# Splitting the cross-attention denominator additions between GpSimd and VectorE by turn instead of by tile parity, with one progress semaphore

A Trainium2 kernel in raw Bass, reviewed for correctness before it was run.

## The reference

~~~python
import numpy as np
import jax
import jax.numpy as jnp
def _softmax(x, axis=-1):
    return jax.nn.softmax(x, axis=axis)
def _gelu(x):
    return jax.nn.gelu(x, approximate=True)
def _silu(x):
    return jax.nn.silu(x)
def _sigmoid(x):
    return jax.nn.sigmoid(x)
def _layernorm(x, axis=-1, eps=1e-05):
    m = jnp.mean(x, axis=axis, keepdims=True)
    v = jnp.var(x, axis=axis, keepdims=True)
    return (x - m) / jnp.sqrt(v + eps)
def _scatter_add(tgt, idx, src, axis=0):
    return tgt.at[idx].add(src)
def _segment_sum(src, seg, n):
    return jax.ops.segment_sum(src, seg, n)
kernel_name = 'mk_decoder_postln_d1_seqx_r4_3b62a7'
def setup_inputs(seed: int=0):
    np.random.seed(seed)
    _w = jnp.asarray
    def _rec_inputs():
        import jax
        import jax.numpy as jnp
        _rk = jax.random.key(seed)
        x = 7.22e-05 + 1 * jax.random.normal(jax.random.fold_in(_rk, 1), (16, 256, 512), jnp.float32)
        _lenS = 256 - jax.random.randint(jax.random.fold_in(_rk, 7), (16,), 0, max(1, 256 // 4) + 1, jnp.int32)
        _lenS2 = 256 - jax.random.randint(jax.random.fold_in(_rk, 8), (16,), 0, max(1, 256 // 4) + 1, jnp.int32)
        _ctx_2048P = jax.random.normal(jax.random.fold_in(_rk, 11), (16, 16, 512), jnp.float32)
        _ctx_2048c = jax.random.dirichlet(jax.random.fold_in(_rk, 511), 0.3 * jnp.ones((16,), jnp.float32), (16, 256))
        _ctx_2048t = jnp.einsum('bsk,bkd->bsd', _ctx_2048c, _ctx_2048P)
        _ctx_2048t = _ctx_2048t * jax.lax.rsqrt(jnp.mean(jnp.square(_ctx_2048t)) + 1e-12) * 0.953939
        ctx_2048 = 4.13588e-05 + 0.999923 * (_ctx_2048t + 0.3 * jax.random.normal(jax.random.fold_in(_rk, 611), (16, 256, 512), jnp.float32))
        return (x, ctx_2048)
    x, ctx_2048 = _rec_inputs()
    def _L0_attn_setup():
        import jax, jax.numpy as jnp
        import numpy as np
        E = 512
        H = 3
        key = jax.random.key(seed)
        ks = jax.random.split(key, 6)
        B, N = (4, 512)
        x = jax.random.normal(ks[0], (B, N, E), dtype=jnp.float32)
        Wq = jax.random.normal(ks[1], (H, E, E), dtype=jnp.float32) * 0.02
        Wk = jax.random.normal(ks[2], (H, E, E), dtype=jnp.float32) * 0.02
        Wv = jax.random.normal(ks[3], (H, E, E), dtype=jnp.float32) * 0.02
        fc_w = jax.random.normal(ks[4], (E, E), dtype=jnp.float32) * 0.02
        fc_b = jax.random.normal(ks[5], (E,), dtype=jnp.float32) * 0.02
        return {'x': x, 'Wq': Wq, 'Wk': Wk, 'Wv': Wv, 'fc_w': fc_w, 'fc_b': fc_b}
    _L0_attn_all = _L0_attn_setup()
    _L0_attn_in = {k: v for k, v in _L0_attn_all.items() if k in ('Wq', 'Wk', 'Wv', 'fc_w', 'fc_b')}
    del _L0_attn_all
    def _L0_xattn_setup():
        import jax, jax.numpy as jnp
        import numpy as np
        N_HEAD = 8
        key = jax.random.key(seed)
        k1, k2, k3 = jax.random.split(key, 3)
        B, D, L = (4, 256, 512)
        q = jax.random.normal(k1, (B, D, L), dtype=jnp.float32)
        k = jax.random.normal(k2, (B, D, L), dtype=jnp.float32)
        v = jax.random.normal(k3, (B, D, L), dtype=jnp.float32)
        gamma = jnp.ones((), dtype=jnp.float32)
        return {'q': q, 'k': k, 'v': v, 'gamma': gamma}
    _L0_xattn_all = _L0_xattn_setup()
    _L0_xattn_in = {k: v for k, v in _L0_xattn_all.items() if k in ('gamma',)}
    del _L0_xattn_all
    def _L0_ffn_setup():
        import jax, jax.numpy as jnp
        import numpy as np
        D_MODEL = 512
        D_EXPERT = 2048
        EPS = 1e-08
        def ternary_quant(w):
            scale = jnp.mean(jnp.abs(w)) + EPS
            q = jnp.clip(jnp.round(w / scale), -1.0, 1.0) * scale
            return w + jax.lax.stop_gradient(q - w)
        key = jax.random.key(seed)
        k_x, k_up, k_gate, k_down = jax.random.split(key, 4)
        std_in = 1.0 / np.sqrt(D_MODEL)
        std_exp = 1.0 / np.sqrt(D_EXPERT)
        return {'x': jax.random.normal(k_x, (4, 512, D_MODEL), dtype=jnp.float32), 'W_up': jax.random.normal(k_up, (D_EXPERT, D_MODEL), dtype=jnp.float32) * std_in, 'W_gate': jax.random.normal(k_gate, (D_EXPERT, D_MODEL), dtype=jnp.float32) * std_in, 'W_down': jax.random.normal(k_down, (D_MODEL, D_EXPERT), dtype=jnp.float32) * std_exp}
    _L0_ffn_all = _L0_ffn_setup()
    _L0_ffn_in = {k: v for k, v in _L0_ffn_all.items() if k in ('W_up', 'W_gate', 'W_down')}
    del _L0_ffn_all
    return {'x': x, 'ctx_2048': ctx_2048, 'L0_attn_Wq': _L0_attn_in['Wq'], 'L0_attn_Wk': _L0_attn_in['Wk'], 'L0_attn_Wv': _L0_attn_in['Wv'], 'L0_attn_fc_w': _L0_attn_in['fc_w'], 'L0_attn_fc_b': _L0_attn_in['fc_b'], 'L0_xattn_gamma': _L0_xattn_in['gamma'], 'L0_ffn_W_up': _L0_ffn_in['W_up'], 'L0_ffn_W_gate': _L0_ffn_in['W_gate'], 'L0_ffn_W_down': _L0_ffn_in['W_down']}
def reference(x, ctx_2048, L0_attn_Wq, L0_attn_Wk, L0_attn_Wv, L0_attn_fc_w, L0_attn_fc_b, L0_xattn_gamma, L0_ffn_W_up, L0_ffn_W_gate, L0_ffn_W_down):
    import jax
    import jax.numpy as jnp
    def _L0_attn_ref(x, Wq, Wk, Wv, fc_w, fc_b):
        import jax, jax.numpy as jnp
        import numpy as np
        E = 512
        H = 3
        Q = jnp.einsum('bne,hde->hbnd', x, Wq)
        K = jnp.einsum('bne,hde->hbnd', x, Wk)
        V = jnp.einsum('bne,hde->hbnd', x, Wv)
        scale = 1.0 / jnp.sqrt(jnp.float32(E))
        scores = jnp.einsum('hbnd,hbmd->hbnm', Q, K) * scale
        w = jax.nn.softmax(scores, axis=2)
        attn = jnp.einsum('hbnm,hbmd->hbnd', w, V)
        mean = jnp.mean(attn, axis=0)
        return mean @ fc_w.T + fc_b
    def _L0_xattn_ref(q, k, v, gamma):
        import jax, jax.numpy as jnp
        import numpy as np
        N_HEAD = 8
        B, Dq, Lq = q.shape
        Dv, Lk = (v.shape[-2], v.shape[-1])
        h = N_HEAD
        dq = Dq // h
        dv = Dv // h
        qh = q.reshape(B, h, dq, Lq)
        kh = k.reshape(B, h, dq, Lk)
        vh = v.reshape(B, h, dv, Lk)
        scale = 1.0 / jnp.sqrt(jnp.asarray(dq, dtype=q.dtype))
        qk = jnp.einsum('bhdq,bhdl->bhql', qh, kh) * scale
        sm = jax.nn.softmax(qk, axis=-1)
        ret = jnp.einsum('bhql,bhdl->bhdq', sm, vh)
        ret = ret.reshape(B, Dv, Lq)
        return gamma * ret
    def _L0_ffn_ref(x, W_up, W_gate, W_down):
        import jax, jax.numpy as jnp
        import numpy as np
        D_MODEL = 512
        D_EXPERT = 2048
        EPS = 1e-08
        def ternary_quant(w):
            scale = jnp.mean(jnp.abs(w)) + EPS
            q = jnp.clip(jnp.round(w / scale), -1.0, 1.0) * scale
            return w + jax.lax.stop_gradient(q - w)
        wu = ternary_quant(W_up)
        wg = ternary_quant(W_gate)
        wd = ternary_quant(W_down)
        up = jnp.einsum('bsd,ed->bse', x, wu)
        gate = jnp.einsum('bsd,ed->bse', x, wg)
        hidden = jax.nn.silu(up) * gate
        return jnp.einsum('bse,de->bsd', hidden, wd)
    x = _layernorm(x + _L0_attn_ref(x, L0_attn_Wq, L0_attn_Wk, L0_attn_Wv, L0_attn_fc_w, L0_attn_fc_b), axis=-1)
    x = _layernorm(x + _L0_xattn_ref(x, ctx_2048, ctx_2048, L0_xattn_gamma), axis=-1)
    x = _layernorm(x + _L0_ffn_ref(x, L0_ffn_W_up, L0_ffn_W_gate, L0_ffn_W_down), axis=-1)
    return x
_drawn_inputs = setup_inputs
def setup_inputs(seed=0):
    import zlib
    import numpy as np
    out = dict(_drawn_inputs(seed))
    spreads = {}
    factors = {'L0_attn_Wq': 8.0, 'L0_attn_Wk': 8.0, 'L0_attn_Wv': 3.559, 'L0_attn_fc_w': 3.522}
    for name, (base, spread) in spreads.items():
        noise = np.random.default_rng([zlib.crc32(name.encode()), seed]).standard_normal(out[name].shape)
        drawn = base * np.exp(spread * noise) if base else spread * noise
        out[name] = jnp.asarray(drawn.astype(out[name].dtype))
    for name, factor in factors.items():
        out[name] = (out[name] * factor).astype(out[name].dtype)
    return out
~~~

## The kernel before

This version passed the check below.

Parts that the change does not touch are left out, as marked.

~~~python
from contextlib import ExitStack
import concourse.bass as bass
from concourse import mybir
F32 = mybir.dt.float32
F16 = mybir.dt.float16
ACT = mybir.ActivationFunctionType
ALU = mybir.AluOpType
AXX = mybir.AxisListType.X
RMAX = bass.bass_isa.ReduceOp.max
P = 128
EPS_LN = 1e-5
EPS_Q = 1e-8
class Signal:
    def __init__(self, sem, per, by=1):
        self.sem, self.per, self.by = sem, per, by
    def at(self, batch, count):
        return (batch * self.per + count) * self.by
def decoder_layer(nc, x, xT, ctx_n, ctx_t, wq, wk, wv, fcT, fcb, gamma, wu, wg, wd, out):
    B, N, E = x.shape
    H = wq.shape[0]
    F = wu.shape[1]
    KT = E // P
    MT = N // P
    DH = 32
    XH = N // DH
    HG = P // DH
    FT = F // P
    PAIRS = FT // 2
    assert (E, N, XH, PAIRS, H, MT, KT) == (512, 256, 8, 8, 3, 2, 4)
    TOP = 1024.0
    DOWN = 2.0 ** -14
    WTOP = 4096.0
    QS = 64.0
    KTOP = 4096.0
    MROW = 4096.0
    X2S = 32.0
    HS = 2.0 ** -13
    ESC = 1.0 / (DOWN * TOP ** 3 * E ** 0.5)
    ASC = 1.0 / (DOWN * WTOP * H * TOP ** 2)
    XSC = 1.0 / (QS * KTOP * DH ** 0.5)
    DSC = 1.0 / (HS * X2S * X2S)
    BLOCKS = [("G", 0, 0), ("G", 0, 1), ("G", 1, 0), ("G", 1, 1), ("S", 0, 0), ("G", 2, 0), ("G", 2, 1),
              ("S", 1, 0), ("S", 2, 0)] + [("V", h, m) for h in range(H) for m in range(MT)]
    GV = [j for j, b in enumerate(BLOCKS) if b[0] != "S"]
    SB = [j for j, b in enumerate(BLOCKS) if b[0] == "S"]
    NBLK = len(BLOCKS)
    NGV = len(GV)
    TILES = XH * KT
    GT = TILES // MT
    XT = (12, 14)
    S1_TURN = 12
    s1_of = {j: range(GT * j // S1_TURN, GT * (j + 1) // S1_TURN) if j < S1_TURN
             else range(*((0, 0) if j == S1_TURN else (GT + 2 * (j - S1_TURN) - 2, GT + 2 * (j - S1_TURN))))
             for j in range(NBLK)}
    S1_BLOCKS = s1_of[NBLK - 1].stop
    S1_SLOTS = (TILES - S1_BLOCKS) // HG
    assert S1_BLOCKS + HG * S1_SLOTS == TILES and S1_SLOTS < KT
    with ExitStack() as ctx:
        def sb(name, shape, dt):
            return ctx.enter_context(nc.sbuf_tensor(name, shape, dt))
        def signal(name, per, by=1):
            return Signal(ctx.enter_context(nc.semaphore(name)), per, by)
        bank = {n: ctx.enter_context(nc.psum_tensor("bank_" + n, [P, 512], F32))
                for n in ("L0", "L1", "S0", "S1", "U", "G", "O", "T")}
        L = [bank["L0"], bank["L1"]]
        S = [bank["S0"], bank["S1"]]
        BANK = ([bank["U"], bank["G"]] + L) * 4
        BANK = BANK[:NBLK] + [L[1], L[0]]
        T16 = bank["T"][:, :].bitcast(F16)
        def s1_tiles(i, j):
            if isinstance(i, int) and i == 1:
                late = NBLK - S1_BLOCKS // 2
                return range(2 * (j - late), 2 * (j - late + 1)) if j >= late else range(0)
            return s1_of[j]
        def s1_banks(t, ffn):
            return S if t < S1_BLOCKS else [S[1]] if ffn else L + [S[1]]
        def s1_bank(t, ffn):
            banks = s1_banks(t, ffn)
            return banks[(t if t < S1_BLOCKS else t - S1_BLOCKS) % len(banks)]
        def s2_banks(ffn):
            return [S[0]] if ffn else [S[0], bank["U"], bank["G"]]
        A = sb("score_matrix", [P, 2, H, KT, E], F16)
        Bm = sb("value_matrix", [P, 2, H, KT, E], F16)
# ... lines 84 to 103 left out
        Pe_too = work_c[:, 6144:8192].rearrange("p (v e) -> p v e", v=HG)
        Psum = work_c[:, 2048:4096].rearrange("p (v e) -> p v e", v=HG)
        x2 = work_c[:, 4096:5120].rearrange("p (m e) -> p m e", m=MT)
        x2T = work_c[:, 5120:6144].bitcast(F16).rearrange("p (s k n) -> p s k n", s=2, k=KT)
# ... lines 108 to 116 left out
        eps = sb("eps", [P, MT], F32)
        nm = sb("neg_max_rows", [GT, MT, 2, P], F16)
        xmx = sb("cross_max", [P, TILES], F32)
        cm = sb("col_max", [P, H, MT], F32)
        nb = sb("exp_bias", [P, H, MT], F32)
# ... lines 122 to 181 left out
        x1_rdy = signal("x1_rdy", 1)
        q_hi = signal("q_hi", 1)
        q_lo = signal("q_lo", 1)
        q_st = [signal(f"q_st{g}", 3 * HG, 16) for g in range(MT)]
        c_ld = signal("c_ld", 1, 16)
        am_c_rdy = signal("am_c_rdy", 1)
        amr_c_rdy = signal("amr_c_rdy", 1)
        cs_step = signal("cs_step", 3)
        k_hi = signal("k_hi", 1)
        k_lo = signal("k_lo", 1)
        k_st = [signal(f"k_st{g}", 3 * HG, 16) for g in range(MT)]
        ct_ld = signal("ct_ld", 1, 16)
        xsc_rdy = signal("xsc_rdy", 1)
        s1_mm = signal("s1_mm", TILES)
        s1_max = signal("s1_max", TILES)
        nt_mm = signal("nt_mm", MT)
        nm_hi = signal("nm_hi", MT)
        nm_lo = signal("nm_lo", MT)
        nm_st = signal("nm_st", 2 * MT, 16)
        s2_mm = signal("s2_mm", TILES)
        s2_exp = signal("s2_exp", TILES)
        p_add = [signal(f"p_add{k}", TILES // 2) for k in range(2)]
        pv_mm = signal("pv_mm", 8)
        den_mm = signal("den_mm", MT)
        den_inv = signal("den_inv", 2 * MT)
        o_read = signal("o_read", MT)
        x1_copy = signal("x1_copy", 1)
        y2_rdy = signal("y2_rdy", MT)
        x2_rdy = signal("x2_rdy", 1)
        x2_hi = signal("x2_hi", 1)
        x2_lo = signal("x2_lo", 1)
        xt_mm = signal("xt_mm", 2)
        xt_ev = signal("xt_ev", 2)
        u_mm = signal("u_mm", PAIRS)
        g_mm = signal("g_mm", PAIRS)
        th_rdy = signal("th_rdy", PAIRS)
        t_rdy = signal("t_rdy", PAIRS)
        p_rdy = signal("p_rdy", PAIRS)
        h_hi = signal("h_hi", PAIRS)
        h_lo = signal("h_lo", PAIRS)
        dn_mm = signal("dn_mm", PAIRS)
        y3_rdy = signal("y3_rdy", MT)
        out_rdy = signal("out_rdy", 1)
        out_st = signal("out_st", 1, 16)
        ln_st = [signal(f"ln_st{r}", MT) for r in range(3)]
        ln_ag = [signal(f"ln_ag{r}", MT) for r in range(3)]
        ln_ve = [signal(f"ln_ve{r}", 1) for r in range(3)]
        ln_rs = [signal(f"ln_rs{r}", 1) for r in range(3)]
        block = ctx.enter_context(nc.Block())
        pause, pause_x, pause_c = (sc[:, n:n + 1] for n in (18, 19, 20))
        def run_stages(eng, stage_of):
            flags = lambda i: (i < B, 1 <= i <= B, 2 <= i <= B + 1, i + 1 < B, i >= 3)
            for i in range(3):
                stage_of(i, *flags(i))
            with eng.Fori(3, B - 1) as i:
                stage_of(i, *flags(3))
            for i in range(B - 1, B + 3):
                stage_of(i, *flags(i))
        def exp_tiles(u, ffn):
            return Pe if ffn or u % 2 == 0 else Pe_too
        def add_tile(eng, ops, b, n, ffn):
            v = n % HG
            tiles = exp_tiles(n // HG, ffn)
            added = p_add[n % 2]
            eng.wait_ge(s2_exp.sem, s2_exp.at(b, n + 1))
            if n % GT < HG:
                if v < 2:
                    eng.wait_ge(den_mm.sem, den_mm.at(b, n // GT))
                ops.tensor_tensor(Psum[:, v, :], tiles[:, v, :], ones[:, 0:1].to_broadcast([P, E]),
                                  ALU.mult).then_inc(added.sem, 1)
            else:
                eng.wait_ge(added.sem, added.at(b, (n - HG) // 2 + 1))
                ops.tensor_tensor(Psum[:, v, :], Psum[:, v, :], tiles[:, v, :], ALU.add).then_inc(added.sem, 1)
        SEQ = [(wq, 0), (wk, 0), (wq, 1), (wk, 1), (wq, 2), (wk, 2), (fcT, None), (wv, 0), (wv, 1), (wv, 2)]
        SLOT = [0, 1, 2, 3, 4, 0, 1, 2, 3, 4]
        whole_loads = lambda n: SLOT[2:n + 1].count(SLOT[n])
        SLOT_READ = {5: KT, 6: KT, 7: 2 * KT, 8: 2 * KT, 9: 3 * KT}
        B_SPLIT = (2, 3, 4)
        F_SUM = (7, 18)
        ring_of = lambda n: ring[SLOT[n]]
        @block.sync
        def _(sp):
            def load_w(n):
                w, h = SEQ[n]
                src = (w[h] if h is not None else w).rearrange("(k p) e -> p k e", p=P)
                if n in SLOT_READ:
                    sp.wait_ge(ab_mm.sem, ab_mm.at(0, SLOT_READ[n]))
                sp.dma_start(ring_of(n)[:, :].rearrange("p (k e) -> p k e", k=KT), src).then_inc(
                    w_ld[SLOT[n]].sem, 16)
            def load_f(m, c):
                src = [wu, wg, wd][m].rearrange("(k p) f -> p k f", p=P)
                sp.wait_ge(quant.sem, quant.at(0, 4 * (m - 1) + c + 1)) if m else None
                if m < 2:
                    sp.dma_start(stg[:, c, :], src[:, c, :]).then_inc(f_ld[c].sem, 16)
                else:
                    sp.dma_start(stg[:, c, :].rearrange("p (k e) -> p k e", e=E),
                                 src[:, 4 * c:4 * c + 4, :]).then_inc(f_ld[c].sem, 16)
# ... lines 279 to 296 left out
            def stages(i, att, cross, ffn, nxt, last_out):
# ... lines 298 to 329 left out
                if att:
                    for grp in range(MT):
                        if cross:
                            sp.wait_ge(s2_mm.sem, s2_mm.at(b, GT * (grp + 1)))
                        for src, dst, order, done, rdy in ((ksplit, Kst, (0, 0, 1), k_st[grp], k_lo),
                                                           (hl, Qst, (0, 1, 0), q_st[grp], q_lo)):
# ... lines 336 to 344 left out
        def _(pool):
# ... lines 346 to 355 left out
            def all_max(rdy, done, dst, src, b, k=1):
                pool.wait_ge(rdy.sem, rdy.at(b, k))
                if not isinstance(b, int):
                    g.tensor_tensor(pause_c if rdy is am_c_rdy else pause_x, mhalf[:, 0:1], mhalf[:, 0:1],
                                    ALU.add)
                g.partition_all_reduce(dst, src, P, RMAX).then_inc(done.sem, 1)
            def rstd_of(r, b):
                pool.wait_ge(ln_ag[r].sem, ln_ag[r].at(b, MT))
                g.tensor_tensor(ve[r][:, :], mv[r][:, :, 1], eps[:, :], ALU.add).then_inc(ln_ve[r].sem, 1)
                pool.wait_ge(ln_ve[r].sem, ln_ve[r].at(b, 1))
                g.tensor_tensor(rstd[r][:, :], ve[r][:, :], mhalf[:, :], ALU.pow).then_inc(ln_rs[r].sem, 1)
# ... lines 367 to 371 left out
            pool.wait_ge(krow.sem, krow.at(0, 1))
            pool.wait_ge(small_ld.sem, small_ld.at(0, 2))
            def stages(i, att, cross, ffn, nxt, last_out):
                b, f = i - 1, i - 2
                if last_out:
                    rstd_of(2, i - 3)
                if ffn:
                    rstd_of(1, f)
                if att:
                    all_max(am_c_rdy, amr_c_rdy, amr_c, am_c, i)
                    pool.wait_ge(xn_ld.sem, xn_ld.at(i, 1))
                    g.tensor_tensor(xn[:, :, :], xn[:, :, :],
                                    fcb_b[:, :].rearrange("p (a e) -> p a e", a=1).to_broadcast([P, MT, E]),
                                    ALU.add).then_inc(xb_rdy.sem, 1)
                if nxt and not cross:
                    all_max(am_x_rdy, amr_x_rdy, amr_x, am_x, i + 1)
                for u in range(8):
                    if u == 2 and att:
                        rstd_of(0, i)
                    if u == 5 and nxt and cross:
                        all_max(am_x_rdy, amr_x_rdy, amr_x, am_x, i + 1)
                    if cross:
                        for v in range(0, HG, 1 if ffn else 2):
                            add_tile(pool, g, b, u * HG + v, ffn)
            run_stages(pool, stages)
        @block.scalar
        def _(act):
            a = nc.scalar
            def split_hi(dst, n, h):
                act.wait_ge(sw_rdy.sem, sw_rdy.at(0, n + 1))
                if n:
                    act.wait_ge(ab_lo.sem, ab_lo.at(0, H))
                a.activation(dst[:, 0, h].rearrange("p k e -> p (k e)"), raw[n][:, h * KT * E:(h + 1) * KT * E],
                             ACT.Copy, scale=s_w).then_inc(ab_hi.sem, 1)
            def xT_split_hi(b):
                act.wait_ge(xs_step.sem, xs_step.at(b, 3))
                a.activation(xTs[:, 0].rearrange("p k n -> p (k n)"), stage[:, :], ACT.Copy,
                             scale=s_x).then_inc(xT_hi.sem, 1)
            for t in range(2 * H * KT):
                n, row = t // (H * KT), t % (H * KT)
                act.wait_ge(ab_mm.sem, ab_mm.at(0, t + 1))
                a.activation(raw[n][:, row * E:(row + 1) * E], BANK[t % 4][:, :], ACT.Copy).then_inc(ab_ev.sem, 1)
                if t == H * KT:
                    xT_split_hi(0)
                    for h in range(H):
                        split_hi(A, 0, h)
            def stages(i, att, cross, ffn, nxt, last_out):
                b, f = i - 1, i - 2
                def weight_hi(h):
                    act.wait_ge(wsc_rdy.sem, wsc_rdy.at(i, h + 1))
                    for m in range(MT):
                        last = a.activation(ws[:, 0, h, m, :], we[:, h % 2, m, :], ACT.Copy,
                                            scale=r4[:, h, m:m + 1])
                    last.then_inc(w_hi.sem, 1)
                for j, (kind, h, m) in enumerate(BLOCKS):
                    if isinstance(i, int) and i == 0 and j in B_SPLIT:
                        split_hi(Bm, 1, B_SPLIT.index(j))
                    if att:
                        act.wait_ge(l_mm.sem, l_mm.at(i, j + 1))
                        if kind == "S":
                            act.wait_ge(bias_rdy.sem, bias_rdy.at(i, h + 1))
                            if h == 2:
                                act.wait_ge(w_lo.sem, w_lo.at(i, 1))
                            for mt in range(MT):
                                last = a.activation(we[:, h % 2, mt, :], BANK[j][:, mt * N:mt * N + N], ACT.Exp,
                                                    bias=nb[:, h, mt:mt + 1], scale=esc,
                                                    accum_out=sm[:, h, mt:mt + 1])
                            last.then_inc(e_done.sem, 1)
                        else:
                            dst = (Gs[:, h % 2, 0, 2 * m:2 * m + 2, :].rearrange("p k n -> p (k n)")
                                   if kind == "G" else Vs[:, 0, h, m, :])
                            a.activation(dst, BANK[j][:, :], ACT.Copy, scale=DOWN).then_inc(gv_hi.sem, 1)
                        if j - 1 in SB:
                            weight_hi(SB.index(j - 1))
                    if ffn and j == 10:
                        act.wait_ge(x2_rdy.sem, x2_rdy.at(f, 1))
                        if cross:
                            for grp in range(MT):
                                act.wait_ge(q_st[grp].sem, q_st[grp].at(b, 3 * HG))
                        a.activation(hl[:, 0].rearrange("p m e -> p (m e)"),
                                     x2[:, :, :].rearrange("p m e -> p (m e)"), ACT.Copy,
                                     scale=X2S).then_inc(x2_hi.sem, 1)
                    if cross and j == 10:
                        act.wait_ge(q_lo.sem, q_lo.at(b, 1))
                        a.activation(x1[:, :, :].rearrange("p m e -> p (m e)"),
                                     xn[:, :, :].rearrange("p m e -> p (m e)"), ACT.Copy).then_inc(x1_copy.sem, 1)
                    if att and j == 11:
                        act.wait_ge(cs_step.sem, cs_step.at(i, 3))
                        for grp in range(MT):
                            act.wait_ge(k_st[grp].sem, k_st[grp].at(i - 1, 3 * HG))
                        a.activation(ksplit[:, 0].rearrange("p m e -> p (m e)"), stage[:, :], ACT.Copy,
                                     scale=s_c).then_inc(k_hi.sem, 1)
                    if ffn and j in XT:
                        s = XT.index(j)
                        act.wait_ge(xt_mm.sem, xt_mm.at(f, s + 1))
                        a.activation(x2T[:, s].rearrange("p k n -> p (k n)"), T16, ACT.Copy).then_inc(
                            xt_ev.sem, 1)
                def exps(u, v):
                    n = u * HG + v
                    act.wait_ge(s2_mm.sem, s2_mm.at(b, n + 1))
                    held = HG if ffn else 2 * HG
                    if n >= held:
                        added = p_add[n % 2]
                        act.wait_ge(added.sem, added.at(b, (n - held) // 2 + 1))
                    banks = s2_banks(ffn)
                    a.activation(exp_tiles(u, ffn)[:, v, :], banks[n % len(banks)][:, :], ACT.Exp, scale=xsc).then_inc(s2_exp.sem, 1)
                def hidden_hi(u):
                    act.wait_ge(p_rdy.sem, p_rdy.at(f, u + 1))
                    a.activation(hs[:, u % 2, 0].rearrange("p e n -> p (e n)"), th[:, u % 2, :],
                                 ACT.Copy).then_inc(h_hi.sem, 1)
                if nxt and not cross:
                    act.wait_ge(l_mm.sem, l_mm.at(i, NBLK))
                    xT_split_hi(i + 1)
                for u in range(8):
                    if cross:
                        if u == 0:
                            act.wait_ge(xsc_rdy.sem, xsc_rdy.at(b, 1))
                        exps(u, 0)
                    if ffn and u:
                        hidden_hi(u - 1)
                    if cross:
                        exps(u, 1)
                    if ffn:
                        act.wait_ge(u_mm.sem, u_mm.at(f, u + 1))
                        a.activation(th[:, u % 2, :], bank["U"][:, :], ACT.Tanh, scale=half_u).then_inc(
                            th_rdy.sem, 1)
# ... lines 498 to 500 left out
                    if u == 2 and att:
                        act.wait_ge(x1_rdy.sem, x1_rdy.at(i, 1))
                        if ffn:
                            act.wait_ge(xt_mm.sem, xt_mm.at(f, 2))
                        a.activation(hl[:, 0].rearrange("p m e -> p (m e)"),
                                     xn[:, :, :].rearrange("p m e -> p (m e)"), ACT.Copy,
# ... lines 507 to 509 left out
                if ffn:
                    hidden_hi(PAIRS - 1)
            run_stages(act, stages)
        @block.tensor
        def _(pe):
# ... lines 515 to 520 left out
            for t in range(2 * H * KT):
                h, et = t // KT % H, t % KT
                if t < H * KT:
                    nl, nr = 2 * h, 2 * h + 1
                else:
                    nl, nr = 7 + h, 6
                if t and et == 0:
# ... lines 528 to 547 left out
            PARTS = ((0, 0), (0, 1), (1, 0))
            def stages(i, att, cross, ffn, nxt, last_out):
                b, f = i - 1, i - 2
                def s1(t):
                    h, qt = t // KT, t % KT
                    if t % GT == 0:
                        grp = t // GT
                        pe.wait_ge(q_st[grp].sem, q_st[grp].at(b, 3 * HG))
                        pe.wait_ge(k_st[grp].sem, k_st[grp].at(b, 3 * HG))
                    if t == 0:
                        pe.wait_ge(s2_exp.sem, s2_exp.at(b - 1, TILES))
                        pe.wait_ge(s1_max.sem, s1_max.at(b - 1, TILES))
                    else:
                        turns = len(s1_banks(t, ffn))
                        if t >= turns:
                            pe.wait_ge(s1_max.sem, s1_max.at(b, t + 1 - turns))
                        if t == S1_BLOCKS and att and not ffn:
                            pe.wait_ge(y1_rdy.sem, y1_rdy.at(i, MT))
                    t_.matmul(s1_bank(t, ffn)[:, :], Qst[0:96, h, qt * P:(qt + 1) * P], Kst[0:96, h, :], start=True,
                              stop=True).then_inc(s1_mm.sem, 1)
                def max_rows(grp):
                    pe.wait_ge(s1_max.sem, s1_max.at(b, GT * (grp + 1)))
                    if ffn:
                        pe.wait_ge(xt_ev.sem, xt_ev.at(f, grp + 1))
                    t_.transpose(bank["T"][0:GT, 0:P], xmx[:, GT * grp:GT * (grp + 1)],
                                 id32[:, :]).then_inc(nt_mm.sem, 1)
                def denom(batch, grp):
                    for added in p_add:
                        pe.wait_ge(added.sem, added.at(batch, (grp + 1) * GT // 2))
                    pe.wait_ge(nm_lo.sem, nm_lo.at(batch, MT))
                    for v in range(HG):
                        last = t_.matmul(bank["T"][v * DH:(v + 1) * DH, :], ones[:, 0:DH], Psum[:, v, :],
                                         start=True, stop=True, skip_group_check=True)
                    last.then_inc(den_mm.sem, 1)
                for j, (kind, h, m) in enumerate(BLOCKS):
                    pend = list(s1_tiles(i, j)) if cross else []
                    def s1_next():
                        if pend:
                            s1(pend.pop(0))
                    if att:
                        bk = BANK[j]
                        if j == 0:
                            pe.wait_ge(xT_lo.sem, xT_lo.at(i, 1))
                            if isinstance(i, int) and i == 0:
                                pe.wait_ge(ab_lo.sem, ab_lo.at(0, H))
                                pe.wait_ge(ab_ev.sem, ab_ev.at(0, 2 * H * KT))
                        if kind == "V" and isinstance(i, int) and i == 0:
                            pe.wait_ge(ab_lo.sem, ab_lo.at(0, H + h + 1))
                        if j < 2:
                            if ffn:
# ... lines 598 to 603 left out
                        elif (j - 4) in SB:
                            pe.wait_ge(e_done.sem, e_done.at(i, SB.index(j - 4) + 1))
                        else:
                            pe.wait_ge(gv_lo.sem, gv_lo.at(i, GV.index(j - 4) + 1))
                        if kind == "G":
# ... lines 609 to 614 left out
                        elif kind == "S":
                            pe.wait_ge(gv_lo.sem, gv_lo.at(i, GV.index(BLOCKS.index(("G", h, 1))) + 1))
                            for c in range(MT):
# ... lines 618 to 620 left out
                                if c == 0:
                                    s1_next()
                        else:
                            last = split_products(bk[:, :], [
                                (xTs[:, pl, k, m * P:(m + 1) * P], Bm[:, pr, h, k, :])
# ... lines 626 to 635 left out
                    if ffn and j in XT:
# ... lines 637 to 639 left out
                        if s == 0:
                            pe.wait_ge(den_inv.sem, den_inv.at(f, 2 * MT))
                        else:
                            pe.wait_ge(xt_ev.sem, xt_ev.at(f, 1))
                            if cross:
# ... lines 645 to 664 left out
                def s2(u, v):
                    n = u * HG + v
                    h, lt = HG * (u // KT) + v, u % KT
                    if n % GT == 0:
                        pe.wait_ge(nm_st.sem, nm_st.at(b, 2 * (n // GT + 1)))
                        pe.wait_ge(krow.sem, krow.at(0, 1))
                    banks = s2_banks(ffn)
# ... lines 672 to 677 left out
                def hidden(u, W, dst, done, free):
                    for e in range(2):
# ... lines 680 to 684 left out
                        for s in range(2):
# ... lines 686 to 691 left out
                            if cross and s == 0:
                                s2(u, v)
                            if cross and s == 1 and u < S1_SLOTS:
                                s1(S1_BLOCKS + HG * u + v)
                def down(u):
# ... lines 697 to 723 left out
                if cross and not ffn:
                    ahead = len(s2_banks(ffn))
                    for n in range(TILES + ahead):
                        if n < TILES:
                            s2(n // HG, n % HG)
                        if n < HG * S1_SLOTS:
                            s1(S1_BLOCKS + n)
                        if n == HG * S1_SLOTS:
                            max_rows(1)
                        if n >= ahead and (n - ahead) % HG == HG - 1:
                            pv((n - ahead) // HG)
                        if n - ahead == GT - 1:
                            denom(b, 0)
                for u in range(8 if ffn else 0):
                    if u == KT and cross:
                        denom(b, 0)
# ... lines 740 to 743 left out
                    if cross:
                        if u == S1_SLOTS - 1:
                            max_rows(1)
                        pv(u)
# ... lines 748 to 751 left out
        def _(dve):
# ... lines 753 to 798 left out
            def abs_part(m, c):
                dve.wait_ge(f_ld[c].sem, f_ld[c].at(0, m + 1))
                return v_.tensor_reduce(part[:, m, 4 * c:4 * c + 4],
                                        stg[:, c, :].rearrange("p (q e) -> p q e", e=E), AXX, ALU.add,
                                        apply_absolute_value=True)
            def abs_total(m):
                v_.tensor_reduce(tot[:, m:m + 1], part[:, m, :], AXX, ALU.add).then_inc(f_tot.sem, 1)
            def threshold(m):
                dve.wait_ge(f_mm.sem, f_mm.at(0, m + 1))
                step(v_.tensor_scalar(mean_w[:, m:m + 1], bank["O"][:, m:m + 1], 1.0 / (E * F), EPS_Q, ALU.mult,
                                      ALU.add))
                step(v_.tensor_scalar(thr[:, m:m + 1], mean_w[:, m:m + 1], 0.5, None, ALU.mult))
                step(v_.tensor_scalar(nthr[:, m:m + 1], mean_w[:, m:m + 1], -0.5, None, ALU.mult))
            def quantize(m, c):
                W = [Wu, Wg, Wd][m]
                dst = W[:, c, :] if m < 2 else W[:, 4 * c:4 * c + 4, :].rearrange("p k e -> p (k e)")
                step(v_.tensor_scalar(dst, stg[:, c, :], nthr[:, m:m + 1], None, ALU.is_lt))
                v_.scalar_tensor_tensor(dst, stg[:, c, :], thr[:, m:m + 1], dst, ALU.is_gt,
# ... lines 817 to 868 left out
            def stages(i, att, cross, ffn, nxt, last_out):
# ... lines 870 to 884 left out
                def neg_max(grp):
                    dve.wait_ge(nt_mm.sem, nt_mm.at(b, grp + 1))
                    dve.wait_ge(nm_st.sem, nm_st.at(b - 1, 2 * MT))
                    v_.tensor_scalar(nm[:, grp, 0, :], bank["T"][0:GT, 0:P], -1.0 / MROW, None,
                                     ALU.mult).then_inc(nm_hi.sem, 1)
                    dve.wait_ge(nm_hi.sem, nm_hi.at(b, grp + 1))
                    v_.scalar_tensor_tensor(nm[:, grp, 1, :], bank["T"][0:GT, 0:P], -1.0 / MROW,
                                            nm[:, grp, 0, :], ALU.mult, ALU.subtract).then_inc(nm_lo.sem, 1)
                def cross_inv(batch, grp, half):
                    cols = slice(half * E // 2, (half + 1) * E // 2)
                    dve.wait_ge(den_mm.sem, den_mm.at(batch, grp + 1))
                    v_.reciprocal(den[:, cols], bank["T"][:, cols]).then_inc(den_inv.sem, 1)
                def cross_out(batch, grp):
                    dve.wait_ge(den_inv.sem, den_inv.at(batch, 2 * (grp + 1)))
                    dve.wait_ge(pv_mm.sem, pv_mm.at(batch, KT * (grp + 1)))
                    v_.tensor_tensor(den, bank["O"][:, :], den, ALU.mult).then_inc(o_read.sem, 1)
                    dve.wait_ge(o_read.sem, o_read.at(batch, grp + 1))
                    if grp == 0:
                        dve.wait_ge(x1_copy.sem, x1_copy.at(batch, 1))
                    v_.scalar_tensor_tensor(x1[:, grp, :], den, gam[:, 0:1], x1[:, grp, :], ALU.mult,
                                            ALU.add).then_inc(y2_rdy.sem, 1)
                for j, (kind, h, m) in enumerate(BLOCKS):
                    if cross:
                        for t in s1_tiles(i, j)[:1]:
                            cross_max(t)
                    if att:
                        bk = BANK[j]
                        if kind == "S":
# ... lines 913 to 916 left out
                            v_.tensor_scalar(nb[:, h, :], cm[:, h, :], esc, -1.0, ALU.mult,
                                             ALU.mult).then_inc(bias_rdy.sem, 1)
                        else:
                            dve.wait_ge(gv_hi.sem, gv_hi.at(i, GV.index(j) + 1))
                            hi, lo = ([Gs[:, h % 2, s, 2 * m:2 * m + 2, :].rearrange("p k n -> p (k n)")
                                       for s in range(2)] if kind == "G" else [Vs[:, s, h, m, :] for s in range(2)])
                            v_.scalar_tensor_tensor(lo, bk[:, :], DOWN, hi, ALU.mult,
                                                    ALU.subtract).then_inc(gv_lo.sem, 1)
# ... lines 925 to 946 left out
                    if cross and j == 6:
                        dve.wait_ge(s2_exp.sem, s2_exp.at(b - 1, TILES))
                        v_.tensor_scalar(xsc, amr_c, XSC, None, ALU.mult).then_inc(xsc_rdy.sem, 1)
                    if att and j == 8:
# ... lines 951 to 978 left out
                if att:
                    dve.wait_ge(xb_rdy.sem, xb_rdy.at(i, 1))
                    for n in range(MT):
                        dve.wait_ge(l_mm.sem, l_mm.at(i, NBLK + n + 1))
                        v_.scalar_tensor_tensor(xn[:, n, :], BANK[NBLK + n][:, :], asc, xn[:, n, :], ALU.mult,
                                                ALU.add).then_inc(y1_rdy.sem, 1)
                if nxt and not cross:
                    dve.wait_ge(y1_rdy.sem, y1_rdy.at(i, MT))
                    x_scales_back()
                def pair_t(u):
                    dve.wait_ge(th_rdy.sem, th_rdy.at(f, u + 1))
                    v_.scalar_tensor_tensor(th[:, u % 2, :], th[:, u % 2, :], 1.0, bank["U"][:, :], ALU.add,
                                            ALU.mult).then_inc(t_rdy.sem, 1)
                def pair_lo(u):
                    dve.wait_ge(h_hi.sem, h_hi.at(f, u + 1))
                    v_.tensor_tensor(hs[:, u % 2, 1].rearrange("p e n -> p (e n)"), th[:, u % 2, :],
                                     hs[:, u % 2, 0].rearrange("p e n -> p (e n)"),
                                     ALU.subtract).then_inc(h_lo.sem, 1)
                def pair_p(u):
                    dve.wait_ge(g_mm.sem, g_mm.at(f, u + 1))
                    dve.wait_ge(t_rdy.sem, t_rdy.at(f, u + 1))
                    v_.scalar_tensor_tensor(th[:, u % 2, :], th[:, u % 2, :], HS / 2, bank["G"][:, :], ALU.mult,
                                            ALU.mult).then_inc(p_rdy.sem, 1)
                for u in range(8):
                    def maxes(*tiles):
                        if cross and u < S1_SLOTS:
                            for v in tiles:
                                cross_max(S1_BLOCKS + HG * u + v)
                    if cross and not ffn:
                        if u == KT:
                            cross_inv(b, 0, 0)
                            cross_inv(b, 0, 1)
                            cross_out(b, 0)
                        for v in range(HG):
                            if v % 2:
                                add_tile(dve, v_, b, u * HG + v, ffn)
                            maxes(v)
                    else:
                        maxes(0, 1)
                    if u == KT and cross and ffn:
                        cross_inv(b, 0, 0)
                    if ffn and u:
                        pair_lo(u - 1)
                    if ffn:
                        pair_t(u)
                    if u == KT and cross and ffn:
                        cross_inv(b, 0, 1)
                        cross_out(b, 0)
                    if ffn:
                        maxes(2, 3)
                    if ffn:
                        pair_p(u)
                    if u < MT and att:
                        dve.wait_ge(y1_rdy.sem, y1_rdy.at(i, MT))
                        ln_stats(0, i, xn, u)
                    if u == 2 and att:
                        ln_apply(0, i, xn, xn).then_inc(x1_rdy.sem, 1)
                    if u == S1_SLOTS - 1 and cross:
                        neg_max(1)
                    if u == 3 and att:
# ... lines 1039 to 1048 left out
                if ffn:
                    pair_lo(PAIRS - 1)
                    dve.wait_ge(dn_mm.sem, dn_mm.at(f, PAIRS))
                    for n in range(MT):
                        v_.scalar_tensor_tensor(x2[:, n, :], L[n][:, :], gd, x2[:, n, :], ALU.mult,
                                                ALU.add).then_inc(y3_rdy.sem, 1)
                    dve.wait_ge(y3_rdy.sem, y3_rdy.at(f, MT))
            run_stages(dve, stages)
def kernel(x, ctx_2048, L0_attn_Wq, L0_attn_Wk, L0_attn_Wv, L0_attn_fc_w, L0_attn_fc_b, L0_xattn_gamma,
# ... lines 1058 to 1072 left out
    args = [nc.dram_tensor("in_" + n, a.shape, mybir.dt.from_np(a.dtype), kind="ExternalInput").ap()
            for n, a in arrays.items()]
    result = nc.dram_tensor("result", x.shape, F32, kind="ExternalOutput").ap()
# ... lines 1076 to 1079 left out
~~~

## The change

The change redistributes the additions that build `Psum` from the exponentiated tiles in the one stage that has cross-attention but no feed-forward. GpSimd takes the first `S1_SLOTS` turns, while VectorE is busy with the row maxima, and VectorE takes every later turn once those maxima are done. Each engine then owns a consecutive run of tiles, so the two parity semaphores become a single `p_add` counting all 32 tiles of a batch. The waits in `add_tile`, `exps` and `denom` are rewritten as plain tile counts.

~~~diff
--- before.py
+++ after.py
@@ -199,9 +199,9 @@
         nm_lo = signal("nm_lo", MT)
         nm_st = signal("nm_st", 2 * MT, 16)
         s2_mm = signal("s2_mm", TILES)
         s2_exp = signal("s2_exp", TILES)
-        p_add = [signal(f"p_add{k}", TILES // 2) for k in range(2)]
+        p_add = signal("p_add", TILES)
         pv_mm = signal("pv_mm", 8)
         den_mm = signal("den_mm", MT)
         den_inv = signal("den_inv", 2 * MT)
         o_read = signal("o_read", MT)
@@ -241,18 +241,17 @@
             return Pe if ffn or u % 2 == 0 else Pe_too
         def add_tile(eng, ops, b, n, ffn):
             v = n % HG
             tiles = exp_tiles(n // HG, ffn)
-            added = p_add[n % 2]
             eng.wait_ge(s2_exp.sem, s2_exp.at(b, n + 1))
             if n % GT < HG:
-                if v < 2:
+                if v == 0:
                     eng.wait_ge(den_mm.sem, den_mm.at(b, n // GT))
                 ops.tensor_tensor(Psum[:, v, :], tiles[:, v, :], ones[:, 0:1].to_broadcast([P, E]),
-                                  ALU.mult).then_inc(added.sem, 1)
+                                  ALU.mult).then_inc(p_add.sem, 1)
             else:
-                eng.wait_ge(added.sem, added.at(b, (n - HG) // 2 + 1))
-                ops.tensor_tensor(Psum[:, v, :], Psum[:, v, :], tiles[:, v, :], ALU.add).then_inc(added.sem, 1)
+                eng.wait_ge(p_add.sem, p_add.at(b, n - HG + 1))
+                ops.tensor_tensor(Psum[:, v, :], Psum[:, v, :], tiles[:, v, :], ALU.add).then_inc(p_add.sem, 1)
         SEQ = [(wq, 0), (wk, 0), (wq, 1), (wk, 1), (wq, 2), (wk, 2), (fcT, None), (wv, 0), (wv, 1), (wv, 2)]
         SLOT = [0, 1, 2, 3, 4, 0, 1, 2, 3, 4]
         whole_loads = lambda n: SLOT[2:n + 1].count(SLOT[n])
         SLOT_READ = {5: KT, 6: KT, 7: 2 * KT, 8: 2 * KT, 9: 3 * KT}
@@ -389,10 +388,10 @@
                     if u == 2 and att:
                         rstd_of(0, i)
                     if u == 5 and nxt and cross:
                         all_max(am_x_rdy, amr_x_rdy, amr_x, am_x, i + 1)
-                    if cross:
-                        for v in range(0, HG, 1 if ffn else 2):
+                    if cross and (ffn or u < S1_SLOTS):
+                        for v in range(HG):
                             add_tile(pool, g, b, u * HG + v, ffn)
             run_stages(pool, stages)
         @block.scalar
         def _(act):
@@ -470,10 +469,9 @@
                     n = u * HG + v
                     act.wait_ge(s2_mm.sem, s2_mm.at(b, n + 1))
                     held = HG if ffn else 2 * HG
                     if n >= held:
-                        added = p_add[n % 2]
-                        act.wait_ge(added.sem, added.at(b, (n - held) // 2 + 1))
+                        act.wait_ge(p_add.sem, p_add.at(b, n - held + 1))
                     banks = s2_banks(ffn)
                     a.activation(exp_tiles(u, ffn)[:, v, :], banks[n % len(banks)][:, :], ACT.Exp, scale=xsc).then_inc(s2_exp.sem, 1)
                 def hidden_hi(u):
                     act.wait_ge(p_rdy.sem, p_rdy.at(f, u + 1))
@@ -571,10 +569,9 @@
                         pe.wait_ge(xt_ev.sem, xt_ev.at(f, grp + 1))
                     t_.transpose(bank["T"][0:GT, 0:P], xmx[:, GT * grp:GT * (grp + 1)],
                                  id32[:, :]).then_inc(nt_mm.sem, 1)
                 def denom(batch, grp):
-                    for added in p_add:
-                        pe.wait_ge(added.sem, added.at(batch, (grp + 1) * GT // 2))
+                    pe.wait_ge(p_add.sem, p_add.at(batch, (grp + 1) * GT))
                     pe.wait_ge(nm_lo.sem, nm_lo.at(batch, MT))
                     for v in range(HG):
                         last = t_.matmul(bank["T"][v * DH:(v + 1) * DH, :], ones[:, 0:DH], Psum[:, v, :],
                                          start=True, stop=True, skip_group_check=True)
@@ -1009,9 +1006,9 @@
                             cross_inv(b, 0, 0)
                             cross_inv(b, 0, 1)
                             cross_out(b, 0)
                         for v in range(HG):
-                            if v % 2:
+                            if u >= S1_SLOTS:
                                 add_tile(dve, v_, b, u * HG + v, ffn)
                             maxes(v)
                     else:
                         maxes(0, 1)
~~~

## The check

The check is the build for the chip, then a run in the instruction-level simulator with its race detector on. The run must end, and the outputs must be finite and agree with the reference within bounds. The ways it can end:

A. it passes
B. a data race: two accesses to the same memory (SBUF, PSUM or DRAM) that nothing orders, a PSUM bank conflict among them
C. a semaphore race: a wait that different increments can meet, or an increment or clear that is not ordered with a wait and can change what the wait sees
D. deadlock or hang: instructions wait on each other for ever, whether the build finds the cycle, the simulator stops, or the run times out
E. NaN or inf turns up in an output or on the way
F. wrong values: finite, but they differ from the reference by more than the check allows
G. a read of memory that was never written or still holds another tile's data, or an access out of bounds
H. the build refuses the kernel: no space, an operand or instruction that the hardware rules do not allow, or a check of the builder such as low-precision accumulation
I. the chip stops the program with an error

## The review, before the run

**Constants.** `TILES` = 32, `GT` = 16, `HG` = 4, `NBLK` = 15. `s1_of[14]` is `range(18, 20)`, so `S1_BLOCKS` = 20 and `S1_SLOTS` = 3. `cross and not ffn` holds only at i = 1 (b = 0). In that stage GpSimd adds tiles 0..11 and VectorE adds tiles 12..31. From i = 2 to B, GpSimd adds all 32.

**`p_add`, the place that deserves the least trust.** Two engines now increment one semaphore. A wait for `n - HG + 1` means "tile n-HG has been added" only if increments arrive in tile order. Within one engine they do. The handover from tile 11 to tile 12 must therefore be ordered.

- VectorE's tile 12 waits for `s2_exp` >= 13 and `p_add` >= 12-4+1 = 9. That covers GpSimd's tiles 0..8 and leaves tiles 9, 10 and 11 possibly outstanding.
- Tile 12 then increments `p_add`. The value 10 can come from GpSimd's tile 9 or from VectorE's tile 12.
- VectorE's tile 13 waits for `p_add` >= 10, meaning tile 9. Its own tile 12 can satisfy that.
- Tile 14 (>= 11) and tile 15 (>= 12) can likewise be met by VectorE's own increments.

The consequence is on `Psum[:, 1, :]`. GpSimd's tile 9 and VectorE's tile 13 both read and write it. The same holds for 10 against 14 and 11 against 15.

ScalarE is exposed too. `exps` for n = 17 waits for `p_add` >= 10 before overwriting `Pe[:, 1]`, which GpSimd's tile 9 reads (u = 2 and u = 4 both use `Pe`).

**Other edges that might close the gap.**
- `exps` with `held` = 8: tile 12 needs only `p_add` >= 5, and tile 15 needs >= 8.
- VectorE's `ln_apply` at u = 2 depends on `rstd_of(0, i)`. GpSimd issues that before tile 8, so it says nothing about tiles 9..11.
- `neg_max(1)` waits for the transpose in `max_rows(1)`. That follows the maxima, not the additions.
- ScalarE's `x1_rdy` wait at u = 2 delays `exp` 12, which gives GpSimd time. It is timing, not order.
- `denom(b, 0)` requires `p_add` >= 16, but VectorE meets its result only at u = 4, after tiles 12..15.

No visible line orders tiles 9..11 before tile 12's increment. The SBUF and GpSimd pages of the Trainium skill put a two-input GpSimd add at roughly half VectorE's speed. Overlap at the handover is therefore plausible, although `exp` 12 may arrive late enough to hide it in one run. The old parity semaphores each had one incrementing engine during this stage, so they had no such ambiguity.

**Checked and safe.**
- The value 16: tile 16 waits on `den_mm`, which waits for `p_add` >= 16. No later increment can stand in, so `denom` is sound.
- `v == 0` instead of `v < 2`: each group of first tiles now belongs to one engine (0..3 GpSimd, 16..19 VectorE). One wait covers the rest by program order.
- Handover to i = 2: GpSimd's tile 0 of b = 1 waits for `den_mm` = 2, hence `p_add` = 32.
- Feed-forward stages: GpSimd alone increments, so the counts are exact.
- Totals: 12 + 20 = 32 at i = 1 and 32 afterwards, matching `signal("p_add", TILES)`.
- Deadlock: VectorE's own waits for GpSimd's tiles come only from u = 3. GpSimd's `rstd_of(0, i)` needs VectorE's statistics from u = 0 and 1. `denom(b, 0)` needs tiles 12..15, which VectorE adds before `cross_inv` at u = 4. No cycle found.
- Numerics, shapes and dtypes: per-slot operands and addition order are as before. No new buffer or PSUM access appears, and one semaphore fewer is allocated.

The fault is first a semaphore whose threshold two unordered increments can reach. The `Psum` overlap follows from it and could be the first thing reported instead.

Chances: A 0.09, B 0.19, C 0.66, D 0.02, E 0.01, F 0.01, G 0.01, H 0.01, I 0.00.

Forecast: C

## The result

The version failed with a semaphore race.

~~~text
SemaphoreRace: DVE (I-7590) waits for semaphore $170 p_add >= 10, which can be met by Pool (I-593) (incremented it to 10) and also by DVE (I-7587) (incremented it to 13): on hardware the wait may pass after either.
~~~

## The repair

A later version passed the same check. Against the failing version:

~~~diff
--- before.py
+++ after.py
@@ -243,19 +243,20 @@
             v = n % HG
             tiles = exp_tiles(n // HG, ffn)
             eng.wait_ge(s2_exp.sem, s2_exp.at(b, n + 1))
             if n % GT < HG:
                 if v == 0:
                     eng.wait_ge(den_mm.sem, den_mm.at(b, n // GT))
                 ops.tensor_tensor(Psum[:, v, :], tiles[:, v, :], ones[:, 0:1].to_broadcast([P, E]),
                                   ALU.mult).then_inc(p_add.sem, 1)
             else:
-                eng.wait_ge(p_add.sem, p_add.at(b, n - HG + 1))
+                handed = 0 if ffn or n < HG * S1_SLOTS else HG * S1_SLOTS
+                eng.wait_ge(p_add.sem, p_add.at(b, max(n - HG + 1, handed)))
                 ops.tensor_tensor(Psum[:, v, :], Psum[:, v, :], tiles[:, v, :], ALU.add).then_inc(p_add.sem, 1)
         SEQ = [(wq, 0), (wk, 0), (wq, 1), (wk, 1), (wq, 2), (wk, 2), (fcT, None), (wv, 0), (wv, 1), (wv, 2)]
         SLOT = [0, 1, 2, 3, 4, 0, 1, 2, 3, 4]
         whole_loads = lambda n: SLOT[2:n + 1].count(SLOT[n])
         SLOT_READ = {5: KT, 6: KT, 7: 2 * KT, 8: 2 * KT, 9: 3 * KT}
         B_SPLIT = (2, 3, 4)
         F_SUM = (7, 18)
         ring_of = lambda n: ring[SLOT[n]]
         @block.sync
~~~

## Why

**The fault.** The change lets two engines increment one semaphore and leaves the change of owner unordered. In the stage with `cross and not ffn` (i = 1, b = 0), `S1_SLOTS` is 3 and `HG` is 4. The condition `if cross and (ffn or u < S1_SLOTS):` therefore gives GpSimd tiles 0 to 11. On VectorE, `if u >= S1_SLOTS:` gives it tiles 12 to 31. Both end in `.then_inc(p_add.sem, 1)`.

The waiters read the counter as a tile index. `eng.wait_ge(p_add.sem, p_add.at(b, n - HG + 1))` means "tile n - 4 has been added", which is true only if the increments arrive in tile order. Across the handover nothing enforces this:

- Tile 12 waits for 12 - 4 + 1 = 9, so GpSimd's tiles 9, 10 and 11 may still be outstanding when VectorE adds tile 12 and increments.
- Tile 13 waits for 10, meant to be GpSimd's tile 9. With nine GpSimd increments landed, VectorE's own tile 12 brings the count to 10.
- Tiles 14 (11) and 15 (12) follow in the same way.

**The message.** Batch 0 has no offset, so a VectorE wait for `p_add >= 10` is tile 13's. The two increments it names match GpSimd's tenth add, tile 9 (to 10), and VectorE's first add, tile 12 (to 13). In the simulated run VectorE's increment came after all twelve of GpSimd's, so that run kept the intended order. The checker objects because no line forces it.

Behind the ambiguous wait lies a data hazard. Tiles 9 and 13 both read and write `Psum[:, 1, :]`. ScalarE's `exps` for n = 17 also waits for 10 before it overwrites `Pe[:, 1]`, which tile 9's add reads.

The version before did not have this. With `p_add[n % 2]` and GpSimd stepping by 2, each semaphore had a single incrementing engine in that stage.

**The repair.** For n >= 12 outside the feed-forward stages, `handed` is 12, and the wait becomes `max(n - HG + 1, handed)`. Tile 12 now waits for 12 instead of 9. VectorE has not yet incremented at that point, so only GpSimd's twelve adds can meet it. Every VectorE increment of that stage then follows every GpSimd increment of it, and the counter is a tile index again.

This cures the ordering rather than silencing the check: it orders the `Psum` read-modify-writes. It also makes the unchanged waits in `exps` exact, including n = 17 to 19 with thresholds 10 to 12.

Within the repair, tile 12's rise from 9 to 12 is the essential part. Tiles 13 and 14 rise to 12 as well, and tile 15 already waited for 12. Whether those two rises are needed once tile 12 waits for 12 was not run; by the order above they add nothing. From tile 20 on, `n - HG + 1` is at least 17, so `max` changes nothing. For GpSimd's tiles and for the feed-forward stages `handed` is 0 and the wait is as before. The branch with `if v == 0:` and the wait in `denom` are untouched by the repair.

**Not settled.** The runs do not show whether the detector would also have reported `Psum` or `Pe` as a data race, since the semaphore race is the one report shown. Nor do they show how far GpSimd runs ahead of VectorE at the handover.

## On a chip

It could do harm: if VectorE's tile 12 finished while GpSimd's tile 9 was still outstanding, nothing would order tile 13's update of `Psum[:, 1, :]` against tile 9's, and an addition could be lost, giving a wrong softmax denominator. This rests on the code and on the Trainium skill's architecture overview, which says engines run independently and synchronise only through semaphores. No chip run is shown, and in the simulated order GpSimd finished first, so how likely the overlap is remains open.

## The review in hindsight

The review was right in both place and letter. The deciding step was to compute the threshold at the change of owner: "`p_add` >= 12-4+1 = 9. That covers GpSimd's tiles 0..8 and leaves tiles 9, 10 and 11 possibly outstanding." It then took tile 13's wait for 10 and named its two possible sources, GpSimd's tile 9 and VectorE's tile 12, which is the pair in the tool's message. It also searched `x1_rdy`, `rstd_of`, `neg_max(1)` and `denom` for an edge that would close the gap and separated timing from order.

There is a flaw in the supporting argument. It says that the "SBUF and GpSimd pages" put a two-input GpSimd add at roughly half VectorE's speed. The GpSimd page does give about 2×. The SBUF page describes the shared port pair and who blocks whom, with no such ratio. The verdict did not depend on that speed, because the checker asks for order and the simulated run had GpSimd ahead.

## What to carry to other kernels

When one counting semaphore replaces several, list every engine that increments it and ask whether each threshold still names one particular event. Where the work passes from one engine to another, check that the new owner's first increment is ordered after the old owner's last one, by its own wait or by another edge; a threshold carried over from a formula such as n - HG + 1 can fall short by several. A simulated run that happens to keep the right order does not clear the wait: here VectorE's increment came thirteenth and the race was still reported.
